# A change to a kernel

A Trainium2 kernel in raw Bass. Each change is traced through the code before it is run; then its result is given, and at the end why.

## The inputs

The reference program's inputs, by name, type and shape:

~~~text
x: float32 [4, 512, 512]
ctx_2048: float32 [4, 1601, 512]
L0_attn_Wi: float32 [512, 512]
L0_attn_Wf: float32 [512, 512]
L0_attn_Wg: float32 [512, 512]
L0_attn_Wo: float32 [512, 512]
L0_attn_gnorm_w: float32 [512]
L0_xattn_Wq: float32 [512, 512]
L0_xattn_Wk: float32 [512, 512]
L0_xattn_Wv: float32 [512, 512]
L0_ffn_w_ln1: float32 [512]
L0_ffn_wq: float32 [512, 512]
L0_ffn_bq: float32 [512]
L0_ffn_wk: float32 [512, 512]
L0_ffn_bk: float32 [512]
L0_ffn_wv: float32 [512, 512]
L0_ffn_bv: float32 [512]
L0_ffn_wo: float32 [512, 512]
L0_ffn_w_ln2: float32 [512]
L0_ffn_w_router: float32 [512, 8]
L0_ffn_w_gate_e: float32 [8, 512, 352]
L0_ffn_w_up_e: float32 [8, 512, 352]
L0_ffn_w_down_e: float32 [8, 352, 512]
L0_ffn_w_sh_gate: float32 [512, 1408]
L0_ffn_w_sh_up: float32 [512, 1408]
L0_ffn_w_sh_down: float32 [1408, 512]
L0_ffn_w_sh_eg: float32 [512, 1]
~~~

## The kernel

This version passes the check below. Parts that the changes do not touch are left out, as marked.

~~~python
import math
from contextlib import ExitStack
import numpy as np
import concourse.bass as bass
from concourse import mybir
F32 = mybir.dt.float32
F32R = mybir.dt.float32r
BF16 = mybir.dt.bfloat16
ALU = mybir.AluOpType
ACT = mybir.ActivationFunctionType
AX_X = mybir.AxisListType.X
P = 128
B, T, H = 4, 512, 512
KC = H // P
TT = T // P
# ... lines 16 to 18 left out
CT = -(-CTX // P)
LAST = CTX - (CT - 1) * P
HH = XH // 2
HG = 4
NG = HH // HG
SPLIT_ROWS = 6 * XD
SH, SD = 16, 32
NEXP, MI, SI = 8, 352, 1408
# ... lines 27 to 32 left out
    def __init__(self, eng, sem, base=0):
        self.eng, self.sem, self.base, self.n = eng, sem, base, 0
# ... lines 35 to 54 left out
    def sem(self, *names):
        got = [self.nc.alloc_semaphore(self.tag + n) for n in names]
        self.sems += got
        return got if len(got) > 1 else got[0]
# ... lines 59 to 69 left out
    def tile(self, name, at, *shape, dt=F32):
        assert at % 8 == 0 and at + math.prod(shape) <= self.columns
        return self.nc.alloc_sbuf_tensor_at(f"{self.name}_{name}", [P, *shape], dt, offset=self.offset + 4 * at)[:]
def identities(nc, ident, ident16):
    with ExitStack() as stack:
# ... lines 75 to 77 left out
        def _(pool):
# ... lines 79 to 83 left out
def product3(pe, out, lhs_hi, lhs_lo, rhs_hi, rhs_lo, chunks, first=True, last=True):
    terms = [(a, b) for c in range(chunks) for a, b in ((lhs_hi, rhs_hi), (lhs_hi, rhs_lo), (lhs_lo, rhs_hi))]
    for i, (a, b) in enumerate(terms):
        c = i // 3
        mm = pe.matmul(out, a(c), b(c), start=first and i == 0, stop=last and i == len(terms) - 1)
    return mm
def keep_busy(pe, dst, ident, times):
    for _ in range(times):
# ... lines 92 to 96 left out
class CrossStart:
    LOADED, SPLIT, MEANS, ROOTS = 4, 2, 3, 2
    def __init__(self, E):
        U = KC * H
# ... lines 101 to 113 left out
    def tile(self, t):
        return one(self.X[:, bass.ds(self.row(t), 1), :])
# ... lines 116 to 139 left out
def hgrn(nc, X, ident, d):
    with ExitStack() as stack:
        m = Memory(nc, stack, "r_")
        U = KC * H
        E = Region(nc, m, "E", 16 * U + 2 * UNIT_BUFS * XH)
# ... lines 145 to 150 left out
        ahead = CrossStart(E)
# ... lines 152 to 169 left out
        _, bank = m.banks()
# ... lines 171 to 197 left out
        def _(sp):
# ... lines 199 to 224 left out
            for n in range(ahead.LOADED):
                sp.dma_start(ahead.c_raw[:, n], d["ctxT"][0, n].rearrange("p (k t) -> p k t", k=KC)).then_inc(s_c[n], 16)
# ... lines 227 to 229 left out
        def _(pool):
# ... lines 231 to 262 left out
            for i in range(ahead.ROOTS):
                pool.wait_ge(s_qms, i + 1)
                pool.tensor_tensor(ahead.rr[:, i], ahead.ms[:, i], half[:], ALU.pow).then_inc(s_qr, 1)
        @block.scalar
        def _(act):
            def split_piece(i, t):
                act.wait_ge(s_piece[i % 2 * KC + t], 32 if i == 2 else 16)
                act.activation(w_hi[i][:, :, t * P:(t + 1) * P], raw_piece(i, t), ACT.Copy).then_inc(s_whi, 1)
            def split_w(i):
                act.wait_ge(s_wo, 16)
                act.activation(w_hi[i][:], w_raw[i % 2][:], ACT.Copy).then_inc(s_whi, 1)
# ... lines 274 to 278 left out
            for k in range(KC):
                act.wait_ge(s_xk[k], 16)
                act.activation(x_hi[:, 1, k], x_raw[:, k], ACT.Copy).then_inc(s_xhi0, 1)
            for i, t in PIECES[1:8]:
                split_piece(i, t)
            def split_x(b):
# ... lines 285 to 287 left out
                act.activation(x_hi[:, (b + 1) % 2], x_raw[:], ACT.Copy).then_inc(s_xhi, 1)
# ... lines 289 to 295 left out
            def high_queries(j):
# ... lines 297 to 299 left out
                act.activation(ahead.wq_hi[:, ks], w_raw[0][:, ks], ACT.Copy).then_inc(s_wqhi, 1)
            for n in range(B * KC):
# ... lines 302 to 317 left out
                if n == 3 * KC:
                    for i in range(TT):
                        act.wait_ge(s_xt, i + 1)
                        act.activation(x_hi[:, 1, :, i * P:(i + 1) * P], ss_bank[:].rearrange("p (k t) -> p k t", k=KC), ACT.Copy).then_inc(s_xthi, 1)
                if n == B * KC - 1:
                    act.wait_ge(s_kv, 16)
                    act.wait_ge(s_gate, GATES * B)
                    act.activation(ahead.w_hi[:, :, 0:H], w_raw[1][:], ACT.Copy).then_inc(s_kvhi, 1)
# ... lines 326 to 328 left out
                act.activation(o_hi[:, t, :], og[:, n % 2, :], ACT.Copy).then_inc(s_ohi, 1)
# ... lines 330 to 332 left out
            for i in range(TT):
                act.wait_ge(s_q, i + 1)
                act.activation(ahead.raw[:, i], query_bank[i], ACT.Copy).then_inc(s_qraw, 1)
                if i == 1:
                    for n in range(ahead.SPLIT):
                        act.wait_ge(s_c[n], 16)
                        act.wait_ge(s_gate, GATES * B)
                        act.activation(ahead.c_hi[:, n], ahead.c_raw[:, n], ACT.Copy).then_inc(s_chi, 1)
        @block.vector
        def _(dve):
            dve.memset(ones[:], 1.0).then_inc(s_const, 1)
            own = Count(dve, s_dve)
            def split_piece(i, t):
                ts = slice(t * P, (t + 1) * P)
                dve.wait_ge(s_whi, split_before(i, t))
                dve.tensor_tensor(w_lo[i][:, :, ts], raw_piece(i, t), w_hi[i][:, :, ts], ALU.subtract).then_inc(s_wlo, 1)
            split_piece(0, 0)
            for k in range(KC):
                dve.wait_ge(s_xhi0, k + 1)
                dve.tensor_tensor(x_lo[:, 1, k], x_raw[:, k], x_hi[:, 1, k], ALU.subtract).then_inc(s_xlo0, 1)
            for i, t in PIECES[1:8]:
                split_piece(i, t)
            def split_w(i):
                dve.wait_ge(s_whi, len(PIECES) + 1)
                dve.tensor_tensor(w_lo[i][:], w_raw[i % 2][:], w_hi[i][:], ALU.subtract).then_inc(s_wlo, 1)
            def split_x(b):
                dve.wait_ge(s_xhi, b)
                dve.tensor_tensor(x_lo[:, (b + 1) % 2], x_raw[:], x_hi[:, (b + 1) % 2], ALU.subtract).then_inc(s_xlo, 1)
            def low_queries(j):
                ks = slice(j * KC // 2, (j + 1) * KC // 2)
                dve.wait_ge(s_wqhi, j + 1)
                dve.tensor_tensor(ahead.wq_lo[:, ks], w_raw[0][:, ks], ahead.wq_hi[:, ks], ALU.subtract).then_inc(s_wqlo, 1)
# ... lines 365 to 386 left out
            def low_part(n):
                dve.wait_ge(s_ohi, n + 1)
                dve.tensor_tensor(o_lo[:, n % KC, :], og[:, n % 2, :], o_hi[:, n % KC, :], ALU.subtract).then_inc(s_olo, 1)
            def mean_square(i):
# ... lines 391 to 395 left out
                dve.tensor_scalar(ahead.ms[:, i], red[:], 1.0 / XD, 1e-6, ALU.mult, ALU.add).then_inc(s_qms, 1)
            def low_weights(ks):
                dve.wait_ge(s_kvhi, 1)
                for k in ks:
                    dve.tensor_tensor(ahead.w_lo[:, k, 0:H], w_raw[1][:, k], ahead.w_hi[:, k, 0:H], ALU.subtract).then_inc(s_kvlo, 1)
            def low_context(n):
                dve.wait_ge(s_chi, n + 1)
                dve.tensor_tensor(ahead.c_lo[:, n], ahead.c_raw[:, n], ahead.c_hi[:, n], ALU.subtract).then_inc(s_clo, 1)
            def residual(b):
# ... lines 405 to 412 left out
                for t in range(TT):
                    dve.wait_ge(s_y, b * TT + t + 1)
                    dve.scalar_tensor_tensor(X[:, b * TT + t], y_bank[t % 2], rr[:, t:t + 1], X[:, b * TT + t], ALU.mult, ALU.add).then_inc(s_z, 1)
                    if b == 2:
                        ts = slice(t * P, (t + 1) * P)
                        dve.wait_ge(s_xthi, t + 1)
                        dve.tensor_tensor(x_lo[:, 1, :, ts], ss_bank[:].rearrange("p (k t) -> p k t", k=KC), x_hi[:, 1, :, ts], ALU.subtract).then_inc(s_xtlo, 1)
# ... lines 420 to 457 left out
        def _(pe):
# ... lines 459 to 482 left out
            def project(b):
# ... lines 484 to 488 left out
                for t in range(TT):
                    last = pe.matmul(ss_bank[:, t:t + 1], sumsq[:, 1, t * P:(t + 1) * P], ones[:], start=t == 0, stop=True, skip_group_check=True)
                last.then_inc(s_ss, 1)
# ... lines 492 to 509 left out
            def query(i):
# ... lines 511 to 519 left out
                product3(pe, query_bank[i], lambda c: x_hi[:, 1, c, ts], lambda c: x_lo[:, 1, c, ts],
                         lambda c: ahead.wq_hi[:, c, :], lambda c: ahead.wq_lo[:, c, :], KC).then_inc(s_q, 1)
# ... lines 522 to 539 left out
        self.kind, self.i, self.index, self.nth = kind, i, index, nth
        self.normalise = []
class Timeline:
# ... lines 543 to 558 left out
        at = {p.index: p for p in self.items}
# ... lines 560 to 579 left out
    def job_of(self, kind, i):
        if kind == "Q":
            return i // TT * self.JPB + i % TT
        h, lt = divmod(i, CT)
# ... lines 584 to 589 left out
    def unit_of(self, kind, i):
        if kind == "Q":
            return i // TT * self.UPB + i % TT
        h, lt = divmod(i, CT)
# ... lines 594 to 602 left out
    def softmax(self):
# ... lines 604 to 611 left out
        for h, xs in per.items():
            begin, end = (0 if h == 1 else edge(h - 1) - (13 if h % 2 else 10)), edge(h) - (11 if h % 2 else 14)
# ... lines 614 to 676 left out
        self.ahead = put_at["T", B * self.UPB - 1] + 2
        for h in range(1, 2 * B):
            last = put_at["T", self.unit_of("KV", h * CT + CT - 1)]
# ... lines 680 to 683 left out
def cross_attention(nc, X, regions, first, begun, ident, d):
    line = Timeline()
# ... lines 686 to 698 left out
    with ExitStack() as stack:
        m = Memory(nc, stack, "c_")
        R, S, A, Q = regions
        sw_hi, sw_lo, h_hi, h_lo, qk_hi, qk_lo = first
# ... lines 703 to 714 left out
        at = PB * HG * T
# ... lines 716 to 748 left out
        s_put, s_x, s_t, s_q, s_k, s_v = m.sem("put", "x", "t", "q", "k", "v")
# ... lines 750 to 758 left out
        s_qb, s_turned, s_sin, s_cos, s_rot, s_qkhi, s_qklo = m.sem("qb", "turned", "sin", "cos", "rot", "qkhi", "qklo")
# ... lines 760 to 768 left out
        def _(sp):
            def store_keys(piece):
                _, h, first, tiles = line.parts(piece.i)
# ... lines 772 to 777 left out
            def store_values(piece):
                n = piece.i
                h, lt = divmod(n, CT)
                sp.wait_ge(s_v, n + 1)
                sp.dma_start(vd[h // 2, :, lt, h % 2 * HH * VW:(h % 2 + 1) * HH * VW], vt[:, v_buf(n)].rearrange("p h e -> p (h e)")).then_inc(s_vst[v_buf(n)], 16)
# ... lines 783 to 786 left out
            def store(piece):
                if piece.kind == "T" and line.parts(piece.i)[0] == "K":
                    store_keys(piece)
                if piece.kind == "KV":
                    h, lt = divmod(piece.i, CT)
# ... lines 792 to 800 left out
            def load_quad(q, first, last, s_done):
# ... lines 802 to 813 left out
                sp.dma_start(vq[:, buf, first:last].rearrange("p l h e -> p l (h e)"), vd[b, :, first:last, g * HG * VW:(g + 1) * HG * VW]).then_inc(s_done, 16)
# ... lines 815 to 817 left out
                for i, x in pairs:
                    rows = kd[b, c, x * XD:(x + 2) * XD, :, first * P:last * P].rearrange("p r n -> (p r) n")
                    for a in range(2):
                        sp.dma_start(kq[a:P:2, buf, i, first * P:last * P].bitcast(F32), rows).then_inc(s_done, 16)
# ... lines 822 to 859 left out
        def _(pool):
# ... lines 861 to 865 left out
            def split(job):
                _, n = line.kind_of(job)
# ... lines 868 to 871 left out
                pool.tensor_tensor(c_lo[:, job % 2], c_raw[:, n % CB], c_hi[:, job % 2], ALU.subtract).then_inc(s_clo, 1)
# ... lines 873 to 882 left out
            for piece in line.items:
# ... lines 884 to 900 left out
                if piece.kind == "A" and piece.i % line.QUARTERS == line.QUARTERS - 1:
# ... lines 902 to 915 left out
                    pool.tensor_tensor(qk_lo[:, step, i], rot[:, i], qk_hi[:, step, i], ALU.subtract).then_inc(s_qklo, 1)
        @block.scalar
        def _(act):
            def high_part(n):
# ... lines 920 to 923 left out
                act.activation(c_hi[:, job % 2], c_raw[:, n % CB], ACT.Copy).then_inc(s_chi, 1)
# ... lines 925 to 927 left out
            for n in range(line.EARLY):
                if n == 4:
                    act.wait_ge(s_w, 16)
                    act.activation(w_hi[:, :, H:2 * H], w_raw[:], ACT.Copy).then_inc(s_whi, 1)
# ... lines 932 to 939 left out
                act.activation(raw[:, unit % RB, n % CT % 2 * HD:n % CT % 2 * HD + HD], src[:, 0:HD], ACT.Copy).then_inc(s_k, 1)
                if v_stored(n):
                    act.wait_ge(s_vst[v_buf(n)], 16 * v_stored(n))
                act.activation(vt[:, v_buf(n), :, 0:XD], src[:, HD:H].rearrange("p (h e) -> p h e", e=XD), ACT.Copy).then_inc(s_v, 1)
# ... lines 944 to 950 left out
        def _(dve):
# ... lines 952 to 969 left out
            def split_low(n):
                job = line.job_of("KV", n)
                dve.wait_ge(s_chi, n + 1)
                dve.tensor_tensor(c_lo[:, job % 2], c_raw[:, n % CB], c_hi[:, job % 2], ALU.subtract).then_inc(s_clo, 1)
            def low_weights(i):
                ks = slice(i * KC // 2, (i + 1) * KC // 2)
                dve.wait_ge(s_whi, 1)
                dve.tensor_tensor(w_lo[:, ks, H:2 * H], w_raw[:, ks], w_hi[:, ks, H:2 * H], ALU.subtract).then_inc(s_wlo, 1)
            def take(piece, early, units):
# ... lines 979 to 981 left out
                if piece.kind == "X":
# ... lines 983 to 988 left out
                    dve.tensor_tensor(c_lo[:, job % 2], chunks, c_hi[:, job % 2], ALU.subtract).then_inc(s_x, 1)
# ... lines 990 to 1005 left out
                if piece.kind == "T":
# ... lines 1007 to 1022 left out
                    dve.tensor_tensor(lo, chunks, hi, ALU.subtract).then_inc(s_t, 1)
                if piece.kind == "O":
                    b, g = divmod(i, NQ)
                    turned = src[:].rearrange("p (t g e) -> p t g e", t=TT, g=HG)
# ... lines 1027 to 1034 left out
                if piece.kind == "H":
                    dve.wait_ge(s_small, 32)
                    dve.tensor_scalar(h_hi[:, i, :], src[:], w1[:, i:i + 1], None, ALU.mult).then_inc(s_hhi, 1)
                    dve.wait_ge(s_hhi, i + 1)
                    dve.scalar_tensor_tensor(h_lo[:, i, :], src[:], w1[:, i:i + 1], h_hi[:, i, :], ALU.mult, ALU.subtract).then_inc(s_hlo, 1)
# ... lines 1040 to 1065 left out
            def self_attention_ahead(j):
# ... lines 1067 to 1073 left out
                if 4 <= j < 7:
                    dve.wait_ge(s_shi, j - 3)
                    dve.tensor_tensor(sw_lo[j - 4], staged[j - 4], sw_hi[j - 4], ALU.subtract).then_inc(s_slo, 1)
# ... lines 1077 to 1124 left out
        def _(pe):
# ... lines 1126 to 1136 left out
            def put(piece):
                i, dst = piece.i, bank_of(piece)
# ... lines 1139 to 1218 left out
            for k in range(BLOCKS):
# ... lines 1220 to 1222 left out
                    weighted(t)
                if line.fill[k]:
                    put(line.fill[k])
                if line.split_pair[k]:
# ... lines 1227 to 1233 stand in the diff
    w_lo = [R.tile(f"s_lo{i}", (2 * i + 1) * KC * H, KC, H, dt=F32R) for i in range(3)]
    h_hi, h_lo = (S.tile(f"s_h{i}", i * KC * T, KC, T, dt=F32R) for i in range(2))
    qk_hi, qk_lo = (Q.tile(f"s_qk{i}", i * 4 * T, 2, 2, T, dt=F32R) for i in range(2))
    return w_hi, w_lo, h_hi, h_lo, qk_hi, qk_lo
def experts_input(regions):
    R, _, A, _ = regions
    hi = [R.tile(f"g_hi{b}", 2 * b * KC * T, KC, T, dt=F32R) for b in range(B - 1)] + [A.tile("g_hi", 0, KC, T, dt=F32R)]
    lo = [R.tile(f"g_lo{b}", (2 * b + 1) * KC * T, KC, T, dt=F32R) for b in range(B - 1)] + [A.tile("g_lo", KC * T, KC, T, dt=F32R)]
    return hi, lo
def experts_start(regions):
# ... lines 1244 to 1252 stand in the diff
HEADS_AT_ONCE = P // SD
ROUNDS = ((0,), (1, 3), (2,))
MAXIMA = ((3,), (2, 0), (1,))
# ... lines 1256 to 1260 left out
class Steps:
    N = B * KC
    def __init__(self):
# ... lines 1264 to 1267 left out
        for n in range(self.N):
# ... lines 1269 to 1271 left out
            for r in range(NR):
# ... lines 1273 to 1286 left out
                if n == self.N - 1:
                    for kind, b_of, k in ((("R", 0, 0),), (("G", 1, 3), ("R", 1, 0), ("L", 0, 0)), (("L", 1, 0),))[r]:
# ... lines 1289 to 1300 left out
                self.early[n].append(early)
                self.late[n].append(late)
            if n + 1 < self.N:
                self.turn.append(self.item("T", n + 1, 0))
        self.ahead = [self.item("G", B - 2, k) for k in range(KC)]
        self.last = [self.item("O", B - 1, t) for t in range(TT)]
        self.behind = [self.item("G", B - 1, k) for k in range(KC)]
        self.end = [self.item(kind, n, 0) for kind, n in (("R", B - 2), ("L", B - 3), ("R", B - 1), ("L", B - 2), ("L", B - 1))]
        self.roots = [("H", 1), ("H", 2), ("O", 0), ("H", 3), ("O", 1), ("O", 2), ("O", 3)]
    def root(self, kind, b):
        return self.roots.index((kind, b))
    def item(self, kind, n, i):
        nth = self.counts[kind] = self.counts.get(kind, 0) + 1
        if kind == "G" and n >= B - 2:
            bank = i
        elif kind == "R" and n == B - 1:
            bank = HEADS_AT_ONCE
        else:
            bank = 6 + self.spare % 2
            self.spare += 1
        self.items.append(Item(kind, n, i, len(self.items), nth, bank, self.user.get(bank)))
        self.user[bank] = self.items[-1]
        return self.items[-1]
    def find(self, kind, n, i):
        return next(x for x in self.items if (x.kind, x.n, x.i) == (kind, n, i))
def self_attention(nc, X, regions, first, ahead, hx, slots, ident, ident16, d):
# ... lines 1327 to 1329 left out
    line = Steps()
    STEPS = line.N
    widths = (T, T, T - ROUNDS[2][0] * P)
    with ExitStack() as stack:
        m = Memory(nc, stack, "s_")
        R, S, A, Q = regions
        w_hi, w_lo, h_hi, h_lo, qk_hi, qk_lo = first
        U = Region(nc, m, "U", 8 * KC * MI)
        up_hi, up_lo = (U.tile(f"s_up{i}", i * 4 * KC * MI, 2, 2, KC, MI, dt=F32R) for i in range(2))
        AREA, FULL = 2 * KC * MI, KC * H
# ... lines 1340 to 1346 stand in the diff
        v = U.tile("s_v", 0, TT, H)
        cos = U.tile("s_cos", FULL, T)
        qk, rot = (U.tile(f"s_rot{i}", 2 * AREA + 2 * i * T, 2, T) for i in range(2))
        turned = [U.tile("s_turned0", 3 * AREA + FULL, T), m.sb("turned1", [P, T])[:]]
# ... lines 1351 to 1364 left out
        at = (2 * HPC + 2 * RING - 1) * T
# ... lines 1366 to 1374 left out
        s_whi, s_wlo = m.sem("whi", "wlo")
        s_xd, s_uphi, s_uplo = m.sem("xd", "uphi", "uplo")
        s_ss, s_ms, s_r, s_xs, s_put, s_hhi, s_hlo = m.sem("ss", "ms", "r", "xs", "put", "hhi", "hlo")
        s_vs, s_qb, s_tc, s_turned, s_sin, s_rot, s_hi, s_lo = m.sem("vs", "qb", "tc", "turned", "sin", "rot", "hi", "lo")
# ... lines 1379 to 1385 stand in the diff
        signal = lambda item: s_taken if copied(item) else emptied[item.kind]
        m.clear_passed()
        block = stack.enter_context(nc.Block())
        @block.sync
        def _(sp):
            sp.dma_start(wo_raw, d["wo"].rearrange("(k p) n -> p k n", p=P)).then_inc(s_w, 16)
            for dst, src in ((bqk[:], d["bqk"]), (sin, d["sin"].rearrange("p (a n) -> p a n", a=2)), (cos, d["cos"]), (w1[:], d["w1"]), (bv[:], d["bv"])):
                sp.dma_start(dst, src).then_inc(s_ld, 16)
# ... lines 1394 to 1396 left out
            for b in range(B):
                if b == 2:
# ... lines 1399 to 1404 left out
                    sp.dma_start(wr, d["wr"].rearrange("(k p) n -> p k n", p=P)).then_inc(s_ahead, 16)
                    sp.dma_start(w2, d["w2"]).then_inc(s_ahead, 16)
                    for j in range(2):
                        rows = d["sup"][j * P:(j + 1) * P].rearrange("p (k n) -> p k n", k=KC)
                        sp.dma_start(up_raw[:, j, :, 0:CHUNKS[0] * P], rows[:, :, 0:CHUNKS[0] * P]).then_inc(s_ahead, 16)
# ... lines 1410 to 1420 left out
        def _(pool):
# ... lines 1422 to 1431 left out
            def rotate(n, i):
# ... lines 1433 to 1439 left out
                pool.tensor_tensor(rot[:, i], rot[:, i], turned[i], ALU.add).then_inc(s_rot, 1)
# ... lines 1441 to 1444 left out
            for n in range(2, STEPS):
# ... lines 1446 to 1453 left out
                for i in range(2):
                    pool.wait_ge(s_hi, 2 * (n - 2) + i + 1)
                    pool.tensor_tensor(qk_lo[:, n % 2, i], rot[:, i], qk_hi[:, n % 2, i], ALU.subtract).then_inc(s_lo, 1)
# ... lines 1457 to 1464 left out
        def _(act):
# ... lines 1466 to 1478 left out
            def normalise(kind, b, ts):
# ... lines 1480 to 1482 left out
                for t in ts:
# ... lines 1484 to 1486 left out
                    act.activation(xs[:, t], src, ACT.Copy, scale=rr[:, t:t + 1]).then_inc(s_xs, 1)
            def take(item):
# ... lines 1489 to 1491 left out
                if copied(item):
                    if item.nth > 2:
                        act.wait_ge(s_x, item.nth - 2)
                    act.activation(raw[item.nth % 2], src, ACT.Copy).then_inc(s_taken, 1)
                if item.kind == "G":
# ... lines 1497 to 1502 left out
                    act.activation(g_hi[item.n][:, item.i, :], src, ACT.Copy, scale=w2[:, item.i:item.i + 1]).then_inc(s_ghi, 1)
                if item.kind == "H":
                    act.activation(h_hi[:, item.i, :], src, ACT.Copy, scale=w1[:, item.i:item.i + 1]).then_inc(s_hhi, 1)
# ... lines 1506 to 1512 left out
                if item.kind == "V":
                    act.activation(v[:, item.i, :], src, ACT.Copy).then_inc(s_vs, 1)
                if item.kind == "T":
                    if item.n:
                        act.wait_ge(s_st, NR * item.n)
                    act.activation(negm[:], src, ACT.Copy, scale=-1.0).then_inc(s_ng, 1)
# ... lines 1519 to 1526 left out
            act.activation(w_hi[3], wo_raw, ACT.Copy).then_inc(s_whi, 1)
            take(line.values[2])
            take(line.turn[0])
            act.wait_ge(s_ld, 80)
            for n in range(STEPS):
# ... lines 1532 to 1538 stand in the diff
                    act.activation(pT[:, 0, :, 0:widths[r]], psum[:, 0:HPC, 0:widths[r]], ACT.Exp, scale=SCALE).then_inc(s_ex, 1)
                    if n == 0 and r == 0:
                        act.wait_ge(s_wlo, 1)
                    if c == 1 and r < 2 and b + 1 < B:
# ... lines 1543 to 1559 left out
            for t in range(TT):
# ... lines 1561 to 1563 left out
                take(line.ahead[t])
# ... lines 1565 to 1567 left out
            for j in range(2):
                act.activation(up_hi[:, 0, j, :, 0:CHUNKS[0] * P], up_raw[:, j, :, 0:CHUNKS[0] * P], ACT.Copy).then_inc(s_uphi, 1)
# ... lines 1570 to 1574 left out
        def _(dve):
# ... lines 1576 to 1586 left out
            def take(item):
                src, r = bank_of(item), 2 * (item.n - 2) + item.i
                if item.kind == "H":
                    dve.wait_ge(s_hhi, item.nth)
                    dve.scalar_tensor_tensor(h_lo[:, item.i, :], src, w1[:, item.i:item.i + 1], h_hi[:, item.i, :], ALU.mult, ALU.subtract).then_inc(s_hlo, 1)
                if item.kind == "A":
# ... lines 1593 to 1595 left out
                    dve.stream_shuffle(turned[item.i], qk[:, item.i], [(x + SD // 2) % SD for x in range(SD)]).then_inc(s_turned, 1)
                    dve.wait_ge(s_turned, r + 1)
                    swapped = turned[item.i].rearrange("p (a n) -> p a n", a=2)
                    dve.tensor_tensor(swapped, swapped, sin, ALU.mult).then_inc(s_sin, 1)
                if item.kind == "O":
# ... lines 1601 to 1608 left out
                    if item.n == B - 1:
                        dve.wait_ge(s_put, line.ahead[-1].index + 1)
# ... lines 1611 to 1615 left out
                if item.kind == "G":
                    dve.wait_ge(s_ghi, item.nth)
                    dve.scalar_tensor_tensor(g_lo[item.n][:, item.i, :], src, w2[:, item.i:item.i + 1], g_hi[item.n][:, item.i, :], ALU.mult, ALU.subtract).then_inc(s_glo, 1)
                if item.kind == "R":
                    dve.wait_ge(s_put, item.index + 1)
# ... lines 1621 to 1630 stand in the diff
                    dve.wait_ge(s_put, line.turn[n - 1].index + 1)
                else:
                    dve.wait_ge(s_zero, 1)
                for at, t in zip((0, BESIDE), MAXIMA[r]):
                    dve.reduce_max(topx[:, t // 2, t % 2, ::SD], psum[:, 0:HPC, at:at + (t + 1) * P], AX_X).then_inc(s_top, 1)
            def low_output(n):
                dve.wait_ge(s_ahi, n + 1)
                dve.scalar_tensor_tensor(a_lo[:, n % RING, :], a[:], bv[:, n % KC:n % KC + 1], a_hi[:, n % RING, :], ALU.add, ALU.subtract).then_inc(s_alo, 1)
# ... lines 1639 to 1646 left out
            dve.tensor_tensor(w_lo[3], wo_raw, w_hi[3], ALU.subtract).then_inc(s_wlo, 1)
            dve.wait_ge(s_wlo, 1)
            dve.memset(ones, 1.0).then_inc(s_ones, 1)
            for n in range(STEPS):
# ... lines 1651 to 1657 stand in the diff
                    outputs = [x for x in items if x.kind == "O"]
                    others = [x for x in items if x.kind != "O"]
                    if n == STEPS - 1 and r == 1:
                        mean("O", b - 1)
                    if r == NR - 1:
# ... lines 1663 to 1665 left out
                        behind = outputs
# ... lines 1667 to 1695 left out
                for item in behind:
                    take(item)
            def last_low(t):
# ... lines 1699 to 1701 left out
                dve.scalar_tensor_tensor(out, a[:, ts], bv[:, KC - 1:KC], a_hi[:, (STEPS - 1) % RING, ts], ALU.add, ALU.subtract).then_inc(s_alo, 1)
# ... lines 1703 to 1710 left out
            def low_weights(j):
                dve.wait_ge(s_uphi, j + 1)
                dve.tensor_tensor(up_lo[:, 0, j, :, 0:CHUNKS[0] * P], up_raw[:, j, :, 0:CHUNKS[0] * P], up_hi[:, 0, j, :, 0:CHUNKS[0] * P], ALU.subtract).then_inc(s_uplo, 1)
            for item in line.last[0:1] + line.ahead[0:2] + line.last[1:2] + line.ahead[2:4] + line.last[2:3]:
# ... lines 1715 to 1718 left out
            low_weights(0)
            take(line.last[3])
            mean("O", B - 1)
            apart(dve, s_r, line.root("O", B - 1) + 1, s_apart)
            for t in (2, 3):
                dve.tensor_scalar(xs[:, t], xs[:, t], rr[:, t:t + 1], None, ALU.mult).then_inc(s_xd, 1)
            low_weights(1)
            r2, l1, r3, l2, l3 = line.end
            for item in line.behind + [l1, r2, l2, r3, l3]:
                take(item)
        @block.tensor
        def _(pe):
            rows = [slice(SD * j, SD * j + SD) for j in range(HPC)]
            def put(item, part=None):
                dst = bank_of(item)
                if item.old and part != 1:
# ... lines 1735 to 1739 left out
                ends = {"first": part != 1, "last": part != 0}
                h = (lambda k: h_hi[:, k0 + k, :], lambda k: h_lo[:, k0 + k, :])
                if item.kind == "H":
                    pe.wait_ge(s_xs, line.root("H", n) * TT + TT)
                    for t in range(TT):
                        mm = pe.transpose(dst[:, t * P:(t + 1) * P], xs[:, t, i * P:(i + 1) * P], ident[:])
                if item.kind == "A":
# ... lines 1747 to 1749 left out
                    mm = product3(pe, dst, lambda k: w_hi[i][:, k0 + k, fs], lambda k: w_lo[i][:, k0 + k, fs], *h, chunks, **ends)
                if item.kind == "V":
                    if n:
                        pe.wait_ge(s_hlo, n * KC)
                    mm = product3(pe, dst, lambda k: h_hi[:, k0 + k, ts], lambda k: h_lo[:, k0 + k, ts],
                                  lambda k: w_hi[2][:, k0 + k, :], lambda k: w_lo[2][:, k0 + k, :], chunks, **ends)
                if item.kind == "O":
# ... lines 1757 to 1759 left out
                    mm = product3(pe, dst, lambda k: a_hi[:, at(k), ts], lambda k: a_lo[:, at(k), ts],
                                  lambda k: w_hi[3][:, k0 + k, :], lambda k: w_lo[3][:, k0 + k, :], chunks, **ends)
                if item.kind == "G":
# ... lines 1763 to 1767 left out
                    for t in range(TT):
                        mm = pe.transpose(dst[:, t * P:(t + 1) * P], src[:, t, i * P:(i + 1) * P], ident[:])
                if item.kind == "R":
# ... lines 1771 to 1782 stand in the diff
                        mm = pe.transpose(dst[:, t * P:(t + 1) * P], topx[:, t // 2, t % 2, :], ident[:])
                if part != 0:
                    mm.then_inc(s_put, 1)
            def maxima(n, r):
                p, ts = n % 2, MAXIMA[r]
                first, wide = ts[0] * P, len(ts)
                for j in range(HPC):
                    pe.matmul(s_bank[j][:, first:first + wide * P], ident16[:], neg[:, 0:wide, :].rearrange("p a n -> p (a n)"), start=True, stop=False, skip_group_check=True)
                for at, t in zip((0, BESIDE), ts):
                    L = (t + 1) * P
                    for j in range(HPC):
                        mm = pe.matmul(s_bank[j][:, at:at + L], qk_hi[rows[j], p, 0, t * P:L], qk_hi[rows[j], p, 1, 0:L], start=False, stop=True, skip_group_check=True)
# ... lines 1795 to 1883 left out
NTILES = PAIRS + SINGLES
# ... lines 1885 to 1904 left out
        self.turned = self.subs == 1
# ... lines 1906 to 1918 left out
def moe(nc, X, regions, ahead, begun, hx, slots, ident, d, out):
# ... lines 1920 to 1926 left out
    first = [next(x.p for x in passes if x.stage == w) for w in range(stages)]
# ... lines 1928 to 1930 left out
    turned_before = lambda p: sum(x.turned for x in passes[:p])
    turned_chunks = {base(x.p) for x in passes if x.turned}
    routed = lambda w: unit_of(w) is None
    cols = lambda w: MI if routed(w) else CHUNKS[unit_of(w)] * P
    parts = lambda w: NI if routed(w) else CHUNKS[unit_of(w)]
    ysub = lambda p: sum(x.subs for x in passes[:p])
    xsub = lambda p: sum(x.subs for x in passes[:p] if x.shared)
    esub = lambda p: sum(x.subs for x in passes[:p] if not x.shared)
    yslots = nc.dram_tensor("yslots", (SLOTS, H), F32).ap()
# ... lines 1940 to 1946 stand in the diff
        a_hi, a_lo = (A.tile(f"m_a{i}", at_a + i * 2 * NI * T, 2, NI, T, dt=F32R) for i in range(2))
        at_a += 4 * NI * T
        dn_hi = A.tile("m_dn_hi", at_a, NI, H, dt=F32R)
        spare = A.tile("m_spare", at_a + NI * H, H)
        ring = [dn_raw[:, NI - 1], spare]
        RINGS = len(ring)
        U = Region(nc, m, "U", 8 * KC * MI)
# ... lines 1954 to 1959 left out
        before = m.sb("before", [P, NEXP, NEXP])
        ranks_f = m.sb("ranks_f", [P, 2 * NEXP])
        above = act_f.bitcast(BF16).rearrange("p (t i j) -> p t i j", t=NTILE, i=NEXP)
        equal_f = S.tile("m_equal", at_s, NTILE * NEXP * NEXP // 2)
# ... lines 1964 to 1974 left out
        upto, place = (S.tile(f"m_place{i}", at_s + i * NEXP * NTILE, NEXP * NTILE) for i in range(2))
        at_s += 2 * NEXP * NTILE
        slot_f, chosen = (S.tile(f"m_slot{i}", at_s + i * 2 * NTILE, 2, NTILE) for i in range(2))
# ... lines 1978 to 1998 left out
        _, bank = m.banks()
# ... lines 2000 to 2010 left out
        s_turned = m.sem("turned")
# ... lines 2012 to 2015 left out
        s_shift, s_last, s_scaled = m.sem("shift", "last", "scaled")
# ... lines 2017 to 2020 left out
        def _(sp):
            def load_half(w, j):
# ... lines 2023 to 2026 left out
                sp.dma_start(up_raw[:, j, :, 0:cols(w)], rows[:, :, 0:cols(w)]).then_inc(s_up[j], 16)
# ... lines 2028 to 2081 left out
        def _(pool):
# ... lines 2083 to 2145 left out
        def _(act):
            def split_up(w, j):
# ... lines 2148 to 2151 left out
                if w >= 2:
                    act.wait_ge(s_gu, 2 * base(first[w - 1]))
                act.activation(up_hi[:, w % 2, j, :, 0:cols(w)], up_raw[:, j, :, 0:cols(w)], ACT.Copy).then_inc(s_uphi[j], 1)
            def split_down(w):
# ... lines 2156 to 2159 left out
                if w:
                    act.wait_ge(s_y, ysub(first[w]))
                act.activation(dn_hi[:, 0:parts(w)], dn_raw[:, 0:parts(w)], ACT.Copy).then_inc(s_dnhi, 1)
            def high_rows(tile):
# ... lines 2164 to 2170 left out
                for k in range(KC):
                    act.wait_ge(s_tt, 2 * tile + k // 2 + 1)
                    act.activation(t_hi[tile % 2][:, k, 0:width], t_bank[k // 2][:, (k % 2) * TW:(k % 2) * TW + width], ACT.Copy,
                                   scale=w2[:, k:k + 1]).then_inc(s_thi, 1)
# ... lines 2175 to 2178 left out
            act.activation(shared_w[:].unsqueeze(2), logit[:, :, NEXP:NEXP + 1], ACT.Sigmoid).then_inc(s_sg, 1)
            split_down(0)
            for x in passes:
# ... lines 2182 to 2190 left out
                def high_act(i):
# ... lines 2192 to 2195 left out
                    act.activation(a_hi[0:rows, p % 2, i, 0:width], act_f[0:rows, 0:width], ACT.Copy).then_inc(s_ahi, 1)
                def high_turned():
                    act.wait_ge(s_turned, turned_before(p) + 1)
                    act.wait_ge(s_y, ysub(p - 1))
                    act.activation(a_hi[:, p % 2, :, 0:P], gu_bank[base(p) % 2][0][:, 0:NI * P].rearrange("p (i n) -> p i n", i=NI), ACT.Copy).then_inc(s_ahi, 1)
                def results():
                    for s in range(prev.subs):
# ... lines 2203 to 2206 left out
                        act.activation(ys[:, n % NY], y_bank[s], ACT.Copy).then_inc(s_ye, 1)
# ... lines 2208 to 2254 left out
        def _(dve):
            def split_up(w, j):
                dve.wait_ge(s_uphi[j], w + 1)
                dve.tensor_tensor(up_lo[:, w % 2, j, :, 0:cols(w)], up_raw[:, j, :, 0:cols(w)], up_hi[:, w % 2, j, :, 0:cols(w)], ALU.subtract).then_inc(s_uplo[j], 1)
            def split_down(w):
                dve.wait_ge(s_dnhi, w + 1)
                dve.tensor_tensor(dn_lo[:, 0:parts(w)], dn_raw[:, 0:parts(w)], dn_hi[:, 0:parts(w)], ALU.subtract).then_inc(s_dnlo, 1)
# ... lines 2262 to 2276 left out
            def low_act(x, i):
                n, rows, width = base(x.p) + i, x.chunks[i][1], x.width
                dve.wait_ge(s_ahi, n + 1)
                dve.tensor_tensor(a_lo[0:rows, x.p % 2, i, 0:width], act_f[0:rows, 0:width], a_hi[0:rows, x.p % 2, i, 0:width], ALU.subtract).then_inc(s_alo, 1)
            def low_turned(x):
                n = base(x.p)
                dve.wait_ge(s_ahi, n + 1)
                dve.tensor_tensor(a_lo[:, x.p % 2, :, 0:P], gu_bank[n % 2][0][:, 0:NI * P].rearrange("p (i n) -> p i n", i=NI),
                                  a_hi[:, x.p % 2, :, 0:P], ALU.subtract).then_inc(s_alo, 1)
# ... lines 2286 to 2288 left out
            dve.tensor_tensor(prob[:], logit[:, :, 0:NEXP], small[:].unsqueeze(2).to_broadcast([P, NTILE, NEXP]), ALU.subtract).then_inc(s_mid, 1)
# ... lines 2290 to 2333 left out
            def places():
                each = lambda ap: ap.unsqueeze(2).to_broadcast([P, NEXP, NTILE])
                per_tile = lambda ap: ap.unsqueeze(1).to_broadcast([P, NTILES, NEXP])
                halves = count_f[:].unsqueeze(2).to_broadcast([P, NTILES, NEXP])
                placed = by_expert(place[:])
                behind = few_f
# ... lines 2340 to 2404 left out
            def low_rows(tile):
                width = passes[R0 + tile].width
                for k in range(KC):
                    dve.wait_ge(s_thi, KC * tile + k // 2 * 2 + 2)
                    dve.scalar_tensor_tensor(t_lo[tile % 2][:, k, 0:width], t_bank[k // 2][:, (k % 2) * TW:(k % 2) * TW + width], w2[:, k:k + 1],
                                             t_hi[tile % 2][:, k, 0:width], ALU.mult, ALU.subtract).then_inc(s_tlo, 1)
# ... lines 2411 to 2491 left out
        def _(pe):
# ... lines 2493 to 2587 left out
def program(nc, d, out, stop_after=9):
    with ExitStack() as stack:
# ... lines 2590 to 2593 left out
        ident = m.sb("ident", [P, P])
# ... lines 2595 to 2598 left out
        first = first_step(regions)
        ahead = experts_input(regions), experts_start(regions)
        if stop_after > 1:
            cross_attention(nc, X, regions, first, begun, ident, d)
        if stop_after > 2:
            hx = nc.dram_tensor("hx", (B * T, H), F32).ap()
            slots = nc.dram_tensor("slots", (SLOTS, H), F32).ap()
            weights = self_attention(nc, X, regions, first, ahead, hx, slots, ident, ident16, d)
        if stop_after > 3:
            moe(nc, X, regions, ahead, weights, hx, slots, ident, d, out)
# ... lines 2609 to 2612 left out
        def _(sp):
            sp.dma_start(out.rearrange("b (t p) n -> p (b t) n", p=P), X[:]).then_inc(s_out, 16)
            sp.wait_ge(s_out, 16)
def lay_out(i):
    c = np.ascontiguousarray
    a = {}
    x = np.asarray(i["x"]).reshape(B * T, H)
    a["x"] = x
    a["xT"] = c(x.T)
    for n in ("Wi", "Wf", "Wg"):
        a[f"L0_attn_{n}"] = c(np.asarray(i[f"L0_attn_{n}"]).reshape(KC, P, KC, P).transpose(0, 3, 2, 1).reshape(KC, P, KC * P))
    a["L0_attn_Wo"] = c(np.asarray(i["L0_attn_Wo"]).T)
    a["WqT"] = c(np.asarray(i["L0_xattn_Wq"]).T)
    wkv = np.concatenate([np.asarray(i["L0_xattn_Wk"]), np.asarray(i["L0_xattn_Wv"])], 0).reshape(XH * XD, 2, H)
    a["WkvT"] = c(wkv.transpose(2, 1, 0).reshape(H, 2, 2, HH * XD).transpose(0, 2, 1, 3).reshape(H, 2 * XH * XD))
    ctx = np.asarray(i["ctx_2048"])
    ctx = np.concatenate([ctx, np.zeros((B, CT * P - CTX, H), ctx.dtype)], 1)
    a["ctxT"] = c(ctx.reshape(B, CT, P, KC, P).transpose(0, 1, 4, 3, 2).reshape(B, CT, P, KC * P))
    a["gnorm"] = c(np.asarray(i["L0_attn_gnorm_w"]).reshape(KC, P).T)
    ffn = {k[7:]: np.asarray(v) for k, v in i.items() if k.startswith("L0_ffn_")}
    for n in ("wq", "wk", "wv", "wo"):
        a[n] = ffn[n]
    a["w1"] = c(ffn["w_ln1"].reshape(KC, P).T)
    a["w2"] = c(ffn["w_ln2"].reshape(KC, P).T)
# ... lines 2637 to 2643 stand in the diff
            piece = np.take(w, range(at * P, (at + n) * P), 1 if across else 0)
            gap = [(0, 0), (0, SW - n * P)] if across else [(0, SW - n * P), (0, 0)]
            out.append(np.pad(piece, gap))
            at += n
        return np.stack(out)
    layers = lambda g, u, n, width: c(np.stack([g, u], 1).reshape(n, 2, KC, P, width).transpose(0, 1, 3, 2, 4).reshape(n * 2 * P, KC * width))
    a["up"] = layers(ffn["w_gate_e"], ffn["w_up_e"], NEXP, MI)
    a["sup"] = layers(units(ffn["w_sh_gate"], True), units(ffn["w_sh_up"], True), len(CHUNKS), SW)
    down = np.concatenate([ffn["w_down_e"], np.zeros((NEXP, len(IT) * P - MI, H), np.float32)], 1)
    a["dn"] = c(down.reshape(NEXP, len(IT), P, H).transpose(0, 2, 1, 3).reshape(NEXP * P, len(IT) * H))
    a["sdn"] = c(units(ffn["w_sh_down"], False).reshape(len(CHUNKS), SW // P, P, H).transpose(0, 2, 1, 3).reshape(len(CHUNKS) * P, SW // P * H))
    return a
def rotary():
    f = np.float32
    inv = f(1) / np.power(f(1000000.0), np.arange(0, SD, 2, dtype=f) / f(SD))
    angle = np.arange(T, dtype=f)[None, :] * inv[:, None]
    cos, sin = np.cos(angle), np.sin(angle)
    return (np.tile(np.concatenate([cos, cos], 0), (P // SD, 1)).astype(f),
            np.tile(np.concatenate([-sin, sin], 0), (P // SD, 1)).astype(f))
# ... lines 2663 to 2672 left out
~~~

## The check

Each version is built for the chip and then run in the instruction-level simulator with its race detector on. The run must end, and the outputs must be finite and agree with the reference within bounds. A version can fail by a data race, a semaphore race, a deadlock, NaN or inf, wrong values, a read of memory that it has not written, or a refusal by the build. The simulator fills memory that was never written with NaN and refuses most reads of bytes that still belong to an earlier tile. The race detector takes semaphore waits and drains, with what follows from them, as order. Queue order serves between TensorE's matmuls and transposes, except in the row-tile case below; on another engine it does not order a compute instruction's write after an earlier compute instruction's read, whatever the distance. It also counts as data races, when nothing orders them, two engines on one PSUM bank and 32-partition quadrant, reads included; two matmuls from different row tiles of one tiling mode into one bank and quadrant; and two Pool instructions in which different Q7 cores both read or both write the same 16 partitions, the cores being counted from each operand's start partition. A wait on an engine's compute instruction covers its earlier compute instructions. Most reads of SBUF or PSUM bytes last written under another tensor's name are refused, padding included.

## Change 1, to the kernel above

~~~diff
--- before.py
+++ after.py
@@ -1227,7 +1227,7 @@
                     weighted(line.sums[k][1])
             pe.wait_ge(s_ex, UNITS)
             keep_busy(pe, bank[0], ident, 10)
-WR, LG = 72, 16
+LOW, WR = 64, 80
 def first_step(regions):
     R, S, _, Q = regions
     w_hi = [R.tile(f"s_hi{i}", 2 * i * KC * H, KC, H, dt=F32R) for i in range(3)]
@@ -1244,9 +1244,9 @@
     S = regions[1]
     at = 2 * KC * MI
     wr = S.tile("wr", at, KC, WR)
-    wr_hi, wr_lo = (S.tile(f"wr{i}", at + i * KC * WR, KC, WR, dt=F32R) for i in (1, 2))
-    at += 3 * KC * WR
-    return S.tile("up_raw", 0, 2, KC, MI), wr, wr_hi, wr_lo, S.tile("logit", at, B * TT, NEXP + 1), S.tile("w2", at + B * TT * (NEXP + 1), KC)
+    wr_both = S.tile("wr_both", at + KC * WR, KC, WR, dt=F32R)
+    at += 3 * KC * (WR - NEXP)
+    return S.tile("up_raw", 0, 2, KC, MI), wr, wr_both, S.tile("logit", at, B * TT, NEXP + 1), S.tile("w2", at + B * TT * (NEXP + 1), KC)
 class Item:
     def __init__(self, kind, n, i, index, nth, bank, old):
         self.kind, self.n, self.i, self.index, self.nth, self.bank, self.old = kind, n, i, index, nth, bank, old
@@ -1340,7 +1340,7 @@
         areas = U.tile("s_areas", 0, 4, AREA)
         w_hi, w_lo = w_hi + [U.tile("s_w_hi3", AREA, KC, H, dt=F32R)], w_lo + [U.tile("s_w_lo3", 3 * AREA, KC, H, dt=F32R)]
         x_in = [R.tile(f"s_in{i}", i * KC * H, TT, H) for i in (4, 5)]
-        (g_hi, g_lo), (up_raw, wr, wr_hi, wr_lo, logit, w2) = ahead
+        (g_hi, g_lo), (up_raw, wr, wr_both, logit, w2) = ahead
         w1 = m.sb("w1", [P, KC])
         bqk = m.sb("bqk", [P, 2, KC])
         bv = m.sb("bv", [P, KC])
@@ -1379,7 +1379,7 @@
         s_max, s_top, s_ng, s_st, s_ex, s_pv = m.sem("max", "top", "ng", "st", "ex", "pv")
         s_rec, s_a, s_ahi, s_alo, s_taken, s_x1, s_x = m.sem("rec", "a", "ahi", "alo", "taken", "x1", "x")
         s_in, s_ahead, s_wrhi, s_wr = m.sem("in0", "in1"), m.sem("ahead"), m.sem("wrhi"), m.sem("wr")
-        s_ghi, s_glo, s_lt, s_lc = m.sem("ghi", "glo", "lt", "lc")
+        s_ghi, s_glo, s_lt, s_low, s_lc = m.sem("ghi", "glo", "lt", "low", "lc")
         s_ve, s_rstd, s_norm = m.sem("ve", "rstd", "norm")
         emptied = {"H": s_hlo, "A": s_qb, "V": s_vs, "O": s_x, "T": s_ng, "G": s_glo, "R": s_lt, "L": s_lc}
         copied = lambda item: item.kind == "O" and item.n < B - 1
@@ -1532,7 +1532,7 @@
                 b, c = divmod(n, KC)
                 if n == STEPS - 2:
                     act.wait_ge(s_ahead, 64)
-                    act.activation(wr_hi, wr, ACT.Copy).then_inc(s_wrhi, 1)
+                    act.activation(wr_both, wr, ACT.Copy).then_inc(s_wrhi, 1)
                 for r in range(NR):
                     act.wait_ge(s_st, n * NR + r + 1)
                     act.wait_ge(s_pv, n * NR + r)
@@ -1621,10 +1621,13 @@
                     dve.wait_ge(s_rot, 2 * (STEPS - 2))
                     if item.n >= 2:
                         dve.wait_ge(s_put, line.find("L", item.n - 2, 0).index + 1)
-                    dve.tensor_copy(turned[item.n % 2][0:LG, :], src[0:LG, :]).then_inc(s_lt, 1)
+                    dve.tensor_copy(turned[item.n % 2][0:WR, :], src[0:WR, :]).then_inc(s_lt, 1)
                 if item.kind == "L":
                     dve.wait_ge(s_put, item.index + 1)
-                    dve.tensor_copy(logit[:, item.n * TT:(item.n + 1) * TT, :], src[:, 0:TT * LG].rearrange("p (t n) -> p t n", t=TT)[:, :, 0:NEXP + 1]).then_inc(s_lc, 1)
+                    halves, to = src[:, 0:TT * WR].rearrange("p (t n) -> p t n", t=TT), logit[:, item.n * TT:(item.n + 1) * TT, :]
+                    dve.tensor_copy(to, halves[:, :, LOW:LOW + NEXP + 1]).then_inc(s_low, 1)
+                    dve.wait_ge(s_low, item.n + 1)
+                    dve.tensor_tensor(to, halves[:, :, 0:NEXP + 1], to, ALU.add).then_inc(s_lc, 1)
             def maximum(n, r):
                 dve.wait_ge(s_max, n * NR + r + 1)
                 if n:
@@ -1651,7 +1654,7 @@
                 b, c = divmod(n, KC)
                 if n == STEPS - 2:
                     dve.wait_ge(s_wrhi, 1)
-                    dve.tensor_tensor(wr_lo, wr, wr_hi, ALU.subtract).then_inc(s_wr, 1)
+                    dve.tensor_tensor(wr_both[:, :, LOW:WR], wr[:, :, LOW:WR], wr_both[:, :, LOW:WR], ALU.subtract).then_inc(s_wr, 1)
                 behind = []
                 for r in range(NR):
                     items = line.early[n][r] + line.late[n][r]
@@ -1771,12 +1774,12 @@
                     pe.wait_ge(s_wr, 1)
                     for k in range(KC):
                         pe.wait_ge(s_glo, n * KC + k + 1)
-                        mm = product3(pe, dst[0:WR, :], lambda _: wr_hi[:, k, :], lambda _: wr_lo[:, k, :],
-                                      lambda _: g_hi[n][:, k, :], lambda _: g_lo[n][:, k, :], 1, first=k == 0, last=k == KC - 1)
+                        pe.matmul(dst[0:WR, :], wr_both[:, k, :], g_hi[n][:, k, :], start=k == 0, stop=False)
+                        mm = pe.matmul(dst[0:WR, :], wr_both[:, k, :], g_lo[n][:, k, :], start=False, stop=k == KC - 1)
                 if item.kind == "L":
                     pe.wait_ge(s_lt, n + 1)
                     for t in range(TT):
-                        mm = pe.transpose(dst[:, t * LG:(t + 1) * LG], turned[n % 2][0:LG, t * P:(t + 1) * P], ident[0:LG, 0:LG])
+                        mm = pe.transpose(dst[:, t * WR:(t + 1) * WR], turned[n % 2][0:WR, t * P:(t + 1) * P], ident[0:WR, 0:WR])
                 if item.kind == "T":
                     pe.wait_ge(s_top, (n + 1) * TT)
                     for t in range(TT):
@@ -1940,7 +1943,7 @@
     with ExitStack() as stack:
         m = Memory(nc, stack, "m_")
         R, S, A, Q = regions
-        (h_hi, h_lo), (up_raw, _, _, _, logit, w2) = ahead
+        (h_hi, h_lo), (up_raw, _, _, logit, w2) = ahead
         dn_raw, dn_lo = Q.tile("m_dn_raw", 0, NI, H), Q.tile("m_dn_lo", NI * H, NI, H, dt=F32R)
         work = Q.tile("m_work", 2 * NI * H, 2, T)
         at_s, at_a = 2 * KC * MI, 2 * KC * T
@@ -2637,7 +2640,9 @@
     a["bqk"] = c(np.stack([ffn["bq"].reshape(KC, P).T, ffn["bk"].reshape(KC, P).T], 1))
     a["bv"] = c(ffn["bv"].reshape(KC, P).T)
     a["cos"], a["sin"] = rotary()
-    a["wr"] = np.concatenate([ffn["w_router"], ffn["w_sh_eg"], np.zeros((H, 72 - NEXP - 1), np.float32)], 1)
+    a["wr"] = np.zeros((H, WR), np.float32)
+    for at in (0, LOW):
+        a["wr"][:, at:at + NEXP + 1] = np.concatenate([ffn["w_router"], ffn["w_sh_eg"]], 1)
     def units(w, across):
         at, out = 0, []
         for n in CHUNKS:
~~~

### Trace

1. The diff, in order.
 - Constants: `WR, LG = 72, 16` become `LOW, WR = 64, 80`.
 - `experts_start`: `wr_hi` and `wr_lo` become one F32R tile `wr_both` of `[P, KC, 80]` in region S. The tuple shrinks from six to five.
 - `self_attention`: the unpacking follows, and semaphore `s_low` is new.
 - Scalar engine: one Copy of `wr` into `wr_both`.
 - DVE, kind R: the copy into `turned` widens from 16 to 80 rows.
 - DVE, kind L: one copy becomes a copy, a wait and an add.
 - DVE at step `STEPS - 2`: an in-place subtract on columns 64 to 79.
 - PE, kind R: twelve matmuls become eight. PE, kind L: transposes of 80 rows into 80 columns.
 - `moe`: five-name unpacking. `lay_out`: `wr` holds the router weights at columns 0 and 64.

2. Space in S. KC is 4. `wr` takes 4·80 = 320 columns and starts at `at` = 2·4·352 = 2816. `wr_both` starts at 3136 and ends at 3456. `at += 3 * KC * (WR - NEXP)` adds 3·4·72 = 864, so `logit` starts at 3680, where it was before (3·4·72). The offsets 2816 and 3136 divide by 8, as `assert at % 8 == 0` wants. Nothing overlaps and nothing later moves.

3. Names. The return gives `up_raw, wr, wr_both, logit, w2`, and both unpackings take five. In `moe`, `(up_raw, _, _, logit, w2)` puts `logit` fourth, which agrees. All printed uses of `LG`, `wr_hi` and `wr_lo` are gone. `LOW` and `WR` are module globals, so `lay_out` sees them. The declaration of the DRAM `wr` is in left-out lines. The load `d["wr"].rearrange("(k p) n -> p k n", p=P)` needs a width of 80, which the array now has.

4. Does every byte of `wr_both` hold the intended value? `act.activation(wr_both, wr, ACT.Copy)` follows `act.wait_ge(s_ahead, 64)` and writes all 80 columns. The DVE waits `s_wrhi` for 1, then writes `wr[:, :, LOW:WR] - wr_both[:, :, LOW:WR]` over the same 16 columns. Output and second input coincide element by element, with no shift, so no element is overwritten before its own read. Two SBUF inputs start at partition 0, hence in one quadrant. Columns 0 to 8 then hold the rounded weights, 64 to 72 the residues, and the rest zero. The PE waits `s_wr` for 1, which follows from the DVE subtract and hence from the scalar copy. Both halves are ordered.

5. R on the PE. For k = 0: `start=True` with `g_hi`, then `start=False` with `g_lo`. For k = 1 and 2 both accumulate. For k = 3 the last has `stop=True`. Output is 80 partitions by 512 fp32, exactly one 2 KiB bank. The Trainium skill's PSUM page says the first flag clears the bank over the quadrants written, here 0 to 2, and later matmuls have the same 80 rows, so no group is cut. Each k waits `s_glo` at `n * KC + k + 1`, which follows `g_hi` too through `s_ghi`. Rows 0 to 8 become hi·(g_hi + g_lo), rows 64 to 72 lo·(g_hi + g_lo). The sum has the three earlier terms plus lo·lo, so precision does not drop.

6. R on the DVE. `turned[item.n % 2][0:WR, :]` takes 80 rows, all written by the matmuls, so no row is unwritten PSUM. Both `turned` tiles have 128 partitions and 512 columns. The same waits guard the write: `s_rot` at 2·14 = 28 covers Pool's last read of either tile, and for n = 2 and 3 the put of L(n−2) covers the PE's read. `s_lt` still rises once per item.

7. L on the PE. K is 80, the identity is `ident[0:80, 0:80]`, and the outputs sit at columns 0, 80, 160 and 240, ending at 320 of 512. Nothing accumulates, so a `first_mm` clear by the next transpose harms no data. With K = 80 from partition 0 there is one row tile, and no second one enters the bank.

8. L on the DVE. `halves` is `[128, 4, 80]`. The copy reads columns 64 to 72 of each tile into `to`. The add has one PSUM input and one SBUF input, which is legal, since the limit is one PSUM tensor input. It writes `to` in place. The Vector page warns that the pipeline drain does not make a same-engine read after write safe, so the wait on `s_low` carries the order. The bank is released by `s_lc` on the add, the later PSUM read, so no PE write can meet either read.

9. Is `item.n + 1` the right count for `s_low`? It is if the L items come once each in the order 0, 1, 2, 3: values 1, 2, 3, 4. The DVE end order is `line.behind + [l1, r2, l2, r3, l3]`, so L1, L2, L3 ascend. But `("L", 0, 0)` stands in round 1 of the last step, `("L", 1, 0)` in round 2, and `self.end` names `("L", B - 3)`, which is again L1. If the loop body makes an item of each tuple, there are five L items: 0, 1, 1, 2, 3.

10. Following that case: after L0 and the first L1, `s_low` is 2. The second L1's copy raises it to 3, but its wait is for 2 and is already met, so the add could read `logit` while the copy is unfinished: an unordered read after write. L2 would wait for 3 with 3 already there, and likewise L3 for 4. The old code had one instruction per L and would bear a duplicate. Yet lines 1289 to 1300, which say what is done with each tuple, are left out, and a second L1 would be plain wasted work in a tuned schedule. `l1` is taken by name at the end, which makes that its natural place. The printed lines do not settle it.

11. `moe` reads only `logit[:, :, 0:NEXP]` and column `NEXP`, so the nine columns suffice. The host array puts the nine columns at 0 to 8 and 64 to 72, both inside 80.

12. Weighing. Arithmetic, space, legality and releases close. The riskiest new access is the add that reads `to` after the copy, closed by `dve.wait_ge(s_low, item.n + 1)` provided L items are not repeated. A repeat would give a data race on `logit`. The forecast is a pass, with that race as the main alternative.

Verdict before the run: it passes the check (chance of passing: 66 in 100).

### Result

The version failed with a data race.

~~~text
RaceCondition: Single-core race (core 0)
READ(S_logit_2040) without proper synchronization with prior op WRITE(S_logit_2040) which is DVE instruction #1342, but this READ is only synchronized with DVE instructions through #1336.
Prior Instruction I-17264 : DVE TensorCopy wait:S[s_put]>=110 out=[dt.float32@S_logit_2040_set+36:[[144, 128], [1, 36]]] in=[dt.float32@s_psum_set+3648:[[4096, 128], [80, 4], [1, 9]]]  update:S[s_low]++1
Current Instruction I-17266 : DVE TensorTensor wait:S[s_low]>=2 out=[dt.float32@S_logit_2040_set+36:[[144, 128], [1, 36]]] in=[dt.float32@s_psum_set+3584:[[4096, 128], [80, 4], [1, 9]], dt.float32@S_logit_2040_set+36:[[144, 128], [1, 36]]] op=AluOpType.add  update:S[s_lc]++1
~~~

## Trying a fix

Step 10 found this. Offset `+36` is n = 1 (1·4·9). I-17264 writes there; I-17266 waits `s_low` for only 2, a count the repeated L1 has already met, so its read is ordered only through #1336. The count must follow `item.nth`, not `item.n`.

~~~diff
--- before.py
+++ after.py
@@ -1627,5 +1627,5 @@
                     halves, to = src[:, 0:TT * WR].rearrange("p (t n) -> p t n", t=TT), logit[:, item.n * TT:(item.n + 1) * TT, :]
                     dve.tensor_copy(to, halves[:, :, LOW:LOW + NEXP + 1]).then_inc(s_low, 1)
-                    dve.wait_ge(s_low, item.n + 1)
+                    dve.wait_ge(s_low, item.nth)
                     dve.tensor_tensor(to, halves[:, :, 0:NEXP + 1], to, ALU.add).then_inc(s_lc, 1)
             def maximum(n, r):
~~~

`item` numbers each L on creation, so the likely sequence L0, L1, L1, L2, L3 waits for 1 to 5, each exactly its own copy's increment. The risk is a DVE order unlike the creation order, which would deadlock or leave a race. The second L1 copy over the first add's bytes was already accepted in this run. Later R and L items, and the numerical bounds, have not yet been reached, so a second fault could still show. Chance of passing: 88 in 100.

The patched version passed the check.

The run confirms that a count by `item.nth` orders each add behind its own copy, and the bounds hold (not run on a chip). It cures the fault, adds no other order and gives up nothing of the change. "a count the repeated L1 has already met" is wrong: the first L1's copy met it. The forecast's item sequence rested on left-out lines. `s_lt` may keep `n + 1`, since no R item is repeated in the printed lists.

## Why change 1 failed

A wait for at least a count orders a read behind a write only if the count cannot be reached without that write's increment or one that covers it. The Vector page measured stale same-engine reads after a write, and the race detector wants that wait or an explicit drain here. In the passing kernel L was one copy that never read `logit`, so a repeat merely rewrote the same rows. A chip could add the high half to the earlier finished sum instead of the low half (not run).

The trace in hindsight. Step 10 derived the exact failure, then set it aside because a repeated L1 "would be plain wasted work in a tuned schedule". That was an assumption about intent. Step 12 repeated it with "provided L items are not repeated".

The printed code pointed the other way. `("L", 1, 0)` stands in the last step's round 2, one round after `("R", 1, 0)`, just as `("L", 0, 0)` in round 1 comes one round after `("R", 0, 0)`, and `self.end` lists `("L", B - 3)` again. Treating the `self.end` entry as L1's only place left the round 2 entry without a purpose.

Step 8 also closed too early: it said the wait on `s_low` "carries the order" before the count was checked. The patched version makes that true by counting items, repeats included.

Step 6 named too narrow a guard for n = 3: `line.find("L", item.n - 2, 0)` returns the first L1, and the second L1's transposes read the same `turned` tile later. That read is covered because the DVE takes `l1`, and so waits for its put, before `r3`.

The recounted offsets of step 2, the matmul counts and 2·14 = 28 hold.

To carry over. When one instruction becomes a write followed by a read with a wait between them, count how often the code issues it: a threshold taken from the batch number `item.n` fails once an item is repeated, even if the repeat was harmless before.
